# A change to a kernel

A Trainium2 kernel in raw Bass. Each change is traced through the code before it is run; then its result is given, and at the end why.

## The inputs

From the reference program:

~~~python
kernel_name = 'mk_hybrid_d2_jaxref_r8_0c78fb'
~~~

The reference program's inputs, by name, type and shape:

~~~text
L0_attn_a_x: float32 [4, 512, 128]
L0_attn_a_Wq: float32 [4, 128, 128]
L0_attn_a_Wk: float32 [4, 128, 128]
L0_attn_a_Wv: float32 [4, 128, 128]
L0_attn_a_Wo: float32 [4, 128, 128]
L0_attn_a_bo: float32 [4, 128]
L0_attn_a_ln1_g: float32 [4, 128]
L0_attn_a_ln1_b: float32 [4, 128]
L0_attn_a_W1: float32 [4, 128, 512]
L0_attn_a_b1: float32 [4, 512]
L0_attn_a_W2: float32 [4, 512, 128]
L0_attn_a_b2: float32 [4, 128]
L0_attn_a_ln2_g: float32 [4, 128]
L0_attn_a_ln2_b: float32 [4, 128]
L0_attn_b_w_attn: float32 [128, 384]
L0_attn_b_w_proj: float32 [128, 128]
L0_attn_b_embk: float32 [128, 8]
L0_attn_b_embv: float32 [128, 8]
L0_ffn_Wg: float32 [128, 8]
L0_ffn_bg: float32 [8]
L0_ffn_We: float32 [8, 128, 128]
L0_ffn_be: float32 [8, 128]
L1_attn_a_Wq: float32 [128, 128]
L1_attn_a_bq: float32 [128]
L1_attn_a_Wk: float32 [128, 128]
L1_attn_a_bk: float32 [128]
L1_attn_a_Wv: float32 [128, 128]
L1_attn_a_bv: float32 [128]
L1_attn_a_Wo: float32 [128, 128]
L1_attn_a_bo: float32 [128]
L1_attn_a_rel_k_emb: float32 [257, 8]
L1_attn_a_rel_v_emb: float32 [257, 8]
L1_attn_b_Wq: float32 [128, 128]
L1_attn_b_bq: float32 [128]
L1_attn_b_Wk: float32 [128, 128]
L1_attn_b_bk: float32 [128]
L1_attn_b_Wv: float32 [128, 128]
L1_attn_b_bv: float32 [128]
L1_attn_b_k_kernel: float32 [128, 256]
L1_attn_b_k_D: float32 [128]
L1_attn_b_ssm_kernel: float32 [128, 256]
L1_attn_b_D: float32 [128]
L1_attn_b_Wo: float32 [128, 128]
L1_attn_b_bo: float32 [128]
L1_ffn_wqkv: float32 [2, 128, 1536]
L1_ffn_q_scale: float32 [2, 64]
L1_ffn_k_scale: float32 [2, 64]
L1_ffn_wo: float32 [2, 512, 128]
L1_ffn_ln_g: float32 [2, 128]
L1_ffn_ln_b: float32 [2, 128]
L1_ffn_w1: float32 [2, 128, 682]
L1_ffn_b1: float32 [2, 682]
L1_ffn_w2: float32 [2, 341, 128]
L1_ffn_b2: float32 [2, 128]
~~~

## The kernel

This version passes the check below. Parts that the changes do not touch are left out, as marked.

~~~python
from contextlib import ExitStack
import concourse.bass as bass
from concourse import mybir
F32 = mybir.dt.float32
F32R = mybir.dt.float32r
ALU = mybir.AluOpType
ACT = mybir.ActivationFunctionType
AX = mybir.AxisListType
P = 128
C = 4
T = 512
NT = T // P
BANKS = 8
# ... lines 14 to 18 left out
HEADS_R, D_R, QG = 16, 8, 8
GROUPS = T // QG
TILES = C * GROUPS
CHUNKS = TILES // 4
# ... lines 23 to 29 stand in the diff
EV_LO, EV_W = 2 * P, 3 * P
SEG, NEAR_W = 3 * P + QG, 6 * P + QG
EXPERTS = 8
DEPTH_W, HEADS_W, D_W, WIN = 2, 8, 64, 64
# ... lines 34 to 37 left out
def columns(parts):
    at, out = 0, {}
    for name, width in parts:
        out[name] = (at, width)
        at += width
# ... lines 43 to 52 stand in the diff
WE, WE_W = columns([("experts", EXPERTS * P), ("gate", EXPERTS), ("be", P), ("bg", EXPERTS)])
WR, WR_W = columns([("q", 128), ("k", 128), ("v", 128), ("o", 128), ("bq", 1), ("bk", 1), ("bv", 1), ("bo", 1)])
WW, WW_W = columns([
# ... lines 56 to 63 left out
    def __init__(self, kind, n, k, load, stream, norm, updated, shift, affine, rotations, weighed, c=0, w=0, i=0, half=0, which=0, conv=0,
                 x="", pt=0, hp=0, src="", via="", dst="", gain=None, table=None, name="", u=0, tile=None):
# ... lines 66 to 68 left out
        self.affine, self.rotations, self.weighed = affine, rotations, weighed
        self.c, self.w, self.i = c, w, i
        self.half, self.which, self.conv = half, which, conv
        self.x, self.pt, self.hp = x, pt, hp
        self.src, self.via, self.dst = src, via, dst
# ... lines 74 to 115 left out
    banks, before, newest = [], [], [-1] * BANKS
    state = {"tile": 0, "stream": 0, "load": -1, "pool": range(BANKS)}
    lane_norm, lane_shift, lane_stream = [-1] * C, [-1] * C, [0] * C
    def add(kind, load=None, **more):
# ... lines 120 to 394 left out
        self.which, self.G, self.g = which, G, G % BATCH
        self.at = which * TILES + G
        self.batch = G // BATCH
# ... lines 398 to 405 left out
def hybrid_network(nc, ins, scratch, out):
    plan, released, bank_of, tile_before = make_plan()
    ctx = ExitStack()
    with ctx:
        def sb(name, shape, dtype=F32):
            return ctx.enter_context(nc.sbuf_tensor(name, shape, dtype))
        sems = {}
        def sem(name):
            if name not in sems:
                sems[name] = ctx.enter_context(nc.semaphore(name))
            return sems[name]
        bank = [ctx.enter_context(nc.psum_tensor(f"bank{b}", [P, T], F32)) for b in range(BANKS)]
# ... lines 418 to 423 left out
        shifted = sb("shifted", [P, C, T])
        const = sb("const", [P, CONST_W])
        slots = [sb(f"slot{s}", [P, SLOT]) for s in range(2)]
        with nc.sbuf_tensor("table", [P, 8192], F32) as table:
# ... lines 428 to 431 left out
        exact = sb("exact", [P, EXACT_W], F32R)
# ... lines 433 to 437 left out
        def carve(*shape):
            size = 1
            for s in shape:
                size *= s
            a = place[0][:, cursor[0]:cursor[0] + size]
            cursor[0] += size
            assert cursor[0] <= place[1], cursor[0]
            if len(shape) == 1:
                return a
            names = "abcde"[:len(shape)]
            return a.rearrange(f"p ({' '.join(names)}) -> p {' '.join(names)}",
                               **{n: s for n, s in zip(names[1:], shape[1:])})
# ... lines 450 to 453 left out
        PA = carve(3, LOC, 256)
        TA = carve(2, 2, T)
# ... lines 456 to 460 left out
        CN = carve(2, NB_A, LOC, 2, DH_A)
# ... lines 462 to 470 left out
        GL, GE, GG = carve(16, 8), carve(16, 8), carve(16, 8)
# ... lines 472 to 477 left out
        cursor[0] = 0
        place = [low, LOW]
# ... lines 480 to 486 stand in the diff
        cursor[0], place = 0, [halves, WORK_W - LOW]
        A4, AX4 = carve(2, 2, T), carve(2, 2, T)
        B4 = carve(2, T)
        EK_HI, EK_LO = carve(ET_W), carve(ET_W)
        place = [work, WORK_W]
        key_table = work[:, LOW + 2048:LOW + 2048 + ET_W]
# ... lines 493 to 497 left out
        at = WR_W + 2048 + T
# ... lines 499 to 501 left out
        PR = [PR3[:, 0], PR3[:, 1], PR3[:, 2], slots[1][:, WR_W + 2048:WR_W + 2048 + T]]
# ... lines 503 to 507 left out
        PW = carve(3, 4, 256)
# ... lines 509 to 515 left out
        rotary = table[:, 6144:8192].rearrange("p (a t) -> p a t", a=4)
# ... lines 517 to 524 left out
        inverse_dft = table[:, NT * 2 * DFT:NT * 2 * DFT + 2 * FT * T].rearrange("p (a t) -> p a t", a=2 * FT)
        token_io = squared[:, :, :].rearrange("p c (a f) -> p c a f", a=NT)
        token_out = centered[:, :, :].rearrange("p c (a f) -> p c a f", a=NT)
# ... lines 528 to 533 stand in the diff
            a, w = table_[name]
            s = slots[step.load % 2]
            return s[:, a + lo:a + lo + (w if width is None else width)]
# ... lines 537 to 544 stand in the diff
            return bank[bank_of[k]]
        block = ctx.enter_context(nc.Block())
        def source_ready(eng, s, c):
# ... lines 548 to 553 left out
        def reached(eng, name, count):
            if not isinstance(count, int) or count > 0:
                eng.wait_ge(sem(name), count)
        def score_columns(t):
            return t.nk * P if t.which or t.g < 4 else (t.nk - 1) * P + (t.g + 1) * QG
        def core_steps(which):
            for T_ in range(0, STEPS, 2):
                def st(work_, lag, T_=T_):
                    if 0 <= T_ - lag < TILES:
                        work_(Tile(which, T_ - lag))
                yield T_, st
        def batch_after(T_, lag):
            k, rest = divmod(T_ - lag, BATCH)
            return k if rest == 0 and 0 <= k < BATCHES else None
# ... lines 568 to 572 left out
        def _(sp):
# ... lines 574 to 577 left out
            def tables(s):
                if s.which < 2:
                    w = s.which
                    if w == 1:
                        sp.wait_ge(sem("r_head_copied"), BATCHES)
                        sp.wait_ge(sem("r_key_halves"), 2)
# ... lines 584 to 586 left out
                    if w == 0:
                        sp.dma_start(ET8[0:D_R, first:first + rows], embk).then_inc(sem("embk_loaded"), 16)
                    else:
                        for at in (P - 1, SEG + QG - 1):
                            sp.dma_start(ET8[0:D_R, at:at + rows], embk).then_inc(sem("embk_loaded"), 16)
                    sp.dma_start(padded[0:first, :], bc(embv[0:1, :], [first, D_R])).then_inc(sem("embv_padded"), 16)
                    sp.dma_start(padded[first:first + rows, :], embv).then_inc(sem("embv_padded"), 16)
# ... lines 594 to 597 left out
                    if w == 1:
                        sp.dma_start(VT, bass.AP(padded.tensor, EV_LO * D_R, [[4 * D_R, P], [D_R, 4], [1, D_R]])).then_inc(sem("embv_staged"), 16)
                        sp.dma_start(end_left, bass.AP(padded.tensor, 0, [[0, P], [1, D_R]])).then_inc(sem("embv_staged"), 16)
                        sp.dma_start(end_right, bass.AP(padded.tensor, (2 * T - 2) * D_R, [[0, P], [1, D_R]])).then_inc(sem("embv_staged"), 16)
                        relative = scratch[0]
                        sp.wait_ge(sem("embv_relative"), 2)
# ... lines 604 to 606 left out
                        sp.wait_ge(sem("embk_near"), 1)
                    else:
                        sp.wait_ge(sem("embk_widened"), 3)
                    wide = ET_W if w == 0 else NEAR_W
# ... lines 611 to 619 left out
                    else:
                        sp.wait_ge(sem("embv_relative_kept"), 32)
# ... lines 622 to 626 left out
                else:
                    sp.wait_ge(sem("r_head_copied"), 2 * BATCHES)
                    sp.dma_start(table[:, 6144:8192], ins["rotary"]).then_inc(sem("rotary_loaded"), 16)
                    sp.dma_start(table[:, 0:6144], ins["dft"]).then_inc(sem("dft_loaded"), 16)
            def weights(s):
                if s.load >= 2:
                    sp.wait_ge(sem("stream_done"), stage_ends[s.load - 2])
                src = ins["w" + s.name]
                sp.dma_start(slots[s.load % 2][:, 0:src.shape[1]], src).then_inc(sem(f"slot{s.load % 2}_loaded"), 16)
            def w_rotate(s):
                sp.wait_ge(sem("w_sin"), s.n + 1)
                step = D_W // 2
                for a in range(0, P, step):
                    to = a ^ step
                    sp.dma_start(R2[to:to + step, s.n % 3, :], RS[a:a + step, s.n % 3, :]).then_inc(sem(f"w_swapped{s.n % 3}"), 16)
            def enter(s):
                x = ins["x"][s.c].rearrange("(a p) f -> p a f", p=P)
                sp.dma_start(token_io[:, s.c], x).then_inc(sem(f"x_loaded{s.c}"), 16)
            def leave(s):
                sp.wait_ge(sem("token_out_done"), s.n + 1)
# ... lines 647 to 652 stand in the diff
                if s.kind == "w_rotate" and s.load + 1 in loads and loads[s.load + 1] not in order:
                    order.append(loads[s.load + 1])
                if s.kind in ("weights", "tables", "leave", "w_rotate") and s not in order:
# ... lines 656 to 658 left out
            sp.wait_ge(sem("out_written"), 16 * C)
        @block.tensor
        def _(pe):
# ... lines 662 to 666 left out
            def mm(o, l, r, start=True, stop=True):
                return pe.matmul(o, l, r, start=start, stop=stop)
# ... lines 669 to 680 left out
            def norm_mean(s):
                source_ready(pe, s, s.c)
                mm(take(s.k)[:, :], k_("mean"), streams[s.src][:, s.c, :]).then_inc(tile_full, 1)
            def norm_scale(s):
                pe.wait_ge(sem("norm_squared"), s.n + 1)
                mm(take(s.k)[:, :], k_("mean"), squared[:, s.c, :]).then_inc(tile_full, 1)
# ... lines 687 to 697 left out
            def a_context(s):
# ... lines 699 to 706 left out
                for u in range(1, NB_A):
                    dst = o[0:64, (u - 1) * 65:u * 65]
# ... lines 709 to 771 left out
            def gate(s):
                o = take(s.k)
                for c in range(C):
                    pe.wait_ge(sem("norm_done"), C * s.norm + c + 1)
                    for a in range(NT):
                        dst = o[:, (c * NT + a) * 8:(c * NT + a + 1) * 8]
# ... lines 778 to 808 left out
            def core(s):
# ... lines 810 to 813 left out
                pe.wait_ge(sem("r_constants"), 1)
# ... lines 815 to 821 left out
                def spread(t):
                    if t.g % 4 == 0:
# ... lines 824 to 828 left out
                        rows_ = A4 if s.which == 0 else AX4
                        for half in range(2):
                            to = QG * D_R * (1 - half)
# ... lines 832 to 843 left out
                def scores(t):
# ... lines 845 to 857 left out
                    if s.which == 0:
                        last = mm(o[:, (t.nk - 1) * P:t.nk * P], exact_("causal_query"),
# ... lines 860 to 866 stand in the diff
                        last = pe.transpose(o[:, b * P:(b + 1) * P], PR[t.G % 4][:, b * P:(b + 1) * P], ident)
                    last.then_inc(sem("r_turned"), 1)
                def embedded(t):
                    pe.wait_ge(sem("r_turn_copied"), t.at + 1)
                    if t.G % QUAD == 0:
                        reached(pe, "r_chosen", t.at // QUAD - 1)
# ... lines 873 to 877 left out
                    for j, b in enumerate(blocks):
                        apart, first = b - t.block + 1, (P - QG - QG * t.g) * D_R
                        if b < 0:
                            rows_ = k_("zeros")
                        elif s.which and t.block < 2:
                            rows_ = near_right[apart][:, first:first + QG * D_R]
                        else:
                            rows_ = value_table[:, P * D_R * apart + first:P * D_R * apart + first + QG * D_R]
                        for part in range(2):
                            to = 64 * (j % 2) + 32 * part
                            own = slice(QG // 2 * (1 - part), QG // 2 * (2 - part))
                            by_head = o[to:to + 32].rearrange("p (h q) -> p h q", h=HEADS_R)
                            last = mm(by_head[:, :, own], rows_[:, 32 * part:32 * part + 32],
                                      PT[:, t.slot, max(b, 0), :, t.cols][:, :, own],
# ... lines 892 to 897 stand in the diff
                        return
                    lane, block = divmod(k, NT)
                    nk = NT if s.which else block + 1
                    two = sorted((2 * k % 3, (2 * k + 1) % 3))
                    moving = PT[:, two[0]:two[1] + 1:two[1] - two[0]]
# ... lines 903 to 909 stand in the diff
                                      start=((b, i) == steps[0]), stop=((b, i) == steps[-1]))
                        if (b, i) == steps[-1]:
                            last.then_inc(sem("r_values"), 1)
                def fold(T_):
                    for half, lag in enumerate(FOLDS[s.which]):
                        k = batch_after(T_, lag)
                        if k is None:
                            continue
                        pe.wait_ge(sem("r_chosen"), (base + BATCH * k + QG * (half + 1)) // QUAD)
# ... lines 919 to 925 left out
                        else:
                            pe.wait_ge(sem("r_diagonal"), min(CHUNKS * 2, CHUNKS + (T_ - 4) // 4 + 1))
                            reached(pe, "r_position_copied", 4 * folds_before(s.which, T_))
                            for i in range(4):
                                for to in range(C):
                                    last = mm(bank[6][32 * to:32 * to + 32, 0:64], k_("fold")[:, 32 * i:32 * i + 32],
                                              WB[:, half, C * i + to, :], start=(i == 0), stop=(i == 3))
                        last.then_inc(sem("r_folded"), 1)
                for T_, st in core_steps(s.which):
                    st(scores, SCORES)
                    st(scores, SCORES - 1)
# ... lines 937 to 942 stand in the diff
                        values(T_)
                        values(T_ + 1)
                        fold(T_)
                        values(T_ + 2)
                        values(T_ + 3)
                pe.wait_ge(sem("r_head_copied"), BATCHES * (s.which + 1))
                if s.which:
                    pe.wait_ge(sem("r_position_added"), 2 * BATCHES)
            def r_out(s):
                o = take(s.k)[:, :]
                mm(o, wt(s, WR, "o"), centered[:, s.c, :]).then_inc(tile_full, 1)
            def w_rotate(s):
                pe.wait_ge(sem("shift_done"), C * s.shift + s.c + 1)
                mm(take(s.k)[:, :], wt(s, WW, s.x, s.pt * P, P), shifted[:, s.c, :]).then_inc(tile_full, 1)
            def w_length(s):
                pe.wait_ge(sem("w_squared"), s.n + 1)
                mm(take(s.k)[:, :], k_("pair_ones"), SQW[:, s.which, :]).then_inc(tile_full, 1)
            def w_value(s):
                mm(take(s.k)[:, :], shifted[:, s.c, s.i * P:(s.i + 1) * P], wt(s, WW, "v")).then_inc(tile_full, 1)
            def w_scores(s):
                pe.wait_ge(sem("w_scaled"), 8 * (s.n // 8) + 2 * s.hp + 2)
                banks = [take(s.k + a) for a in range(2)]
                for u in range(2):
                    i = s.i + u
                    lo = 0 if i else WIN
                    for a in range(2):
                        rows_ = slice(D_W * a, D_W * a + D_W)
# ... lines 970 to 1076 left out
        def _(act):
# ... lines 1078 to 1080 left out
            def copy(dst, src):
                return act.activation(dst, src, ACT.Identity)
# ... lines 1083 to 1111 left out
            def a_turn(s):
                i = s.i % 2
                src, dst = full(s.k), TA[:, i, 0, :]
                if s.w:
                    copy(dst, src[:, :]).then_inc(sem("a_turned_act"), 1)
# ... lines 1117 to 1119 left out
            def a_heads(s):
                act.wait_ge(sem("a_valued"), (NT - 1) * (s.n + 1))
                copy(AT, tile_of(s.tile.k)[:, :]).then_inc(sem("a_heads"), 1)
# ... lines 1123 to 1131 left out
            def gate_turn(s):
                for c in range(C):
                    copy(GST[0:8, c * T:(c + 1) * T], full(s.k + c)[0:8, :]).then_inc(sem("gate_turned"), 1)
# ... lines 1135 to 1149 left out
            def core(s):
                def turned(t):
                    act.wait_ge(sem("r_turned"), t.at + 1)
                    m = t.G // QG
                    if t.G % QG == 0 and m >= 3:
                        act.wait_ge(sem("r_values"), BATCHES * s.which + (m - 3) // 2 + 1)
                    copy(PT[:, t.slot, 0:t.nk, :, t.cols].rearrange("p b h q -> p b q h"),
                         bank[2 + t.G % 2][:, 0:t.nk * P].rearrange("p (b q h) -> p b q h", b=t.nk, q=QG))\
                        .then_inc(sem("r_turn_copied"), 1)
                def exps(t):
# ... lines 1160 to 1171 stand in the diff
                full(s.k)
                act.activation(SQW[:, s.which, :], tile_of(s.k)[:, :], ACT.Square).then_inc(sem("w_squared"), 1)
            def w_length(s):
# ... lines 1175 to 1181 left out
            def w_value(s):
                copy(VW[:, s.c % 2, s.i, :], full(s.k)[:, :]).then_inc(sem("w_v_copied"), 1)
            def w_exps(s):
                small = small_w[:, s.n % 4]
                for u in range(2):
                    lo = 64 if s.i + u else P
                    for a in range(2):
                        row = PW[:, s.n % 3, 2 * u + a, lo:256]
                        one = 2 * u + a
                        act.wait_ge(sem("w_scored"), 4 * s.n + one + 1)
# ... lines 1192 to 1196 left out
            def w_turn(s):
                copy(*turned_columns(s, 0, full(s.k))).then_inc(sem("w_turned_act"), 1)
            def w_heads(s):
                act.wait_ge(sem("w_valued"), s.n + 1)
                copy(AW[:, s.hp, :], tile_of(s.tile.k)[:, :]).then_inc(sem("w_heads_copied"), 1)
# ... lines 1202 to 1206 left out
            def h_kernels(s):
                act.wait_ge(tile_full, s.k + 1)
                copy(KNT[:, :, 0:TAPS], tile_of(s.k)[:, :].rearrange("p (a t) -> p a t", a=2)).then_inc(sem("h_taps"), 1)
                for v in range(2):
                    for part in range(2):
                        copy(SPEC[:, v, part, :], full(s.k + 1 + 2 * v + part)[:, 0:DFT]).then_inc(sem("h_spectra"), 1)
            def h_project(s):
                act.activation(KH[:, s.c, :], full(s.k)[:, :], ACT.Identity, bias=wt(s, WH, "bk")).then_inc(sem("h_projected"), 1)
                act.activation(VH[:, s.c, :], full(s.k + 1)[:, :], ACT.Identity, bias=wt(s, WH, "bv")).then_inc(sem("h_projected"), 1)
                act.activation(QH[:, s.c, :], full(s.k + 2)[:, :], ACT.Identity, bias=wt(s, WH, "bq")).then_inc(sem("h_projected"), 1)
            def h_turn(s):
                copy(KTH[:, s.n % 2, :, :].rearrange("p a t -> p (a t)"), full(s.k)[:, :]).then_inc(sem("h_turned"), 1)
            def h_forward(s):
                for part in range(2):
                    copy(XH[:, s.n % 2, part, :], full(s.k + part)[:, 0:DFT]).then_inc(sem("h_transformed"), 1)
# ... lines 1222 to 1231 left out
        def _(dve):
            chain = [0]
            def link(instruction):
                chain[0] += 1
                instruction.then_inc(sem("vector_chain"), 1)
                dve.wait_ge(sem("vector_chain"), chain[0])
# ... lines 1238 to 1240 left out
            def tables(s):
                if s.which == 2:
                    return
                if s.which == 0:
                    lo, hi = T - P, T
                    dve.wait_ge(sem("embk_loaded"), 16)
                    dve.tensor_copy(ET8[:, 0:lo], bc(ET8[:, lo:lo + 1], [D_R, lo])).then_inc(sem("embk_widened"), 1)
# ... lines 1248 to 1250 left out
                    link(dve.tensor_tensor(ET8[:, lo:2 * T - 1], ET8[:, lo:2 * T - 1], bc(ET8[:, 0:1], [D_R, 2 * T - 1 - lo]), ALU.subtract))
                    dve.memset(ET8[:, 0:lo], 0.0).then_inc(sem("embk_widened"), 1)
                    return
                dve.wait_ge(sem("embv_staged"), 48)
                row = [P, 4, D_R]
# ... lines 1256 to 1262 stand in the diff
                right, left = P - 1, SEG + QG - 1
                fills = ((right + rows, SEG, right + rows - 1), (SEG, left, left), (0, right, left), (left + rows, NEAR_W + QG - 1, left + rows - 1))
                for lo, hi, one in fills:
                    link(dve.tensor_copy(ET8[:, lo:hi], bc(ET8[:, one:one + 1], [D_R, hi - lo])))
                for lo, hi, one in ((0, right + rows, right + rows), (left, NEAR_W + QG - 1, SEG)):
                    link(dve.tensor_tensor(ET8[:, lo:hi], ET8[:, lo:hi], bc(ET8[:, one:one + 1], [D_R, hi - lo]), ALU.subtract))
# ... lines 1269 to 1274 left out
            def add_residual(s, k, stream, bias=None):
                o = full(k)[:, :]
                if bias is None:
                    step = dve.tensor_tensor(stream[:, s.c, :], o, stream[:, s.c, :], ALU.add)
                else:
                    step = dve.scalar_tensor_tensor(out=stream[:, s.c, :], in0=o, scalar=bias, in1=stream[:, s.c, :],
# ... lines 1281 to 1290 left out
            def norm_scale(s):
                dst = streams[s.dst][:, s.c, :]
# ... lines 1293 to 1297 left out
                else:
                    dve.tensor_tensor(dst, centered[:, s.c, :], squared[:, s.c, :], ALU.mult).then_inc(sem("norm_done"), 1)
# ... lines 1300 to 1303 left out
            def a_project(s):
                b = s.c % 2
                dve.wait_ge(sem("a_rounded"), 2 * s.n + 1)
                dve.scalar_tensor_tensor(out=Q_BOTH[:, b, :], in0=whole_words(Q_HI[:, b, :]), scalar=k_("low_rows"),
                                         in1=full(s.k)[:, :], op0=ALU.mult, op1=ALU.add).then_inc(sem("a_q_split"), 1)
# ... lines 1309 to 1331 left out
            def a_context(s):
# ... lines 1333 to 1335 left out
                own = CN[0:64, s.c % 2, 1:8, :, 1, :]
# ... lines 1337 to 1358 left out
            def a_weigh(s):
                dve.wait_ge(sem("a_exp"), s.n + 1)
                dve.reciprocal(small_a[:, 8 + s.i % 4, 0:LOC], small_a[:, 4 + s.i % 4, 0:LOC]).then_inc(sem("a_inverted"), 1)
# ... lines 1362 to 1365 left out
            def gate(s):
                v = "p (t e) -> p t e"
                wide = [P, 16, EXPERTS]
# ... lines 1369 to 1372 left out
                dve.tensor_tensor(GL, GG, bc(gmax.unsqueeze(2), wide), ALU.subtract).then_inc(sem("gate_shifted"), 1)
# ... lines 1374 to 1378 left out
                other, own = bc(GG.unsqueeze(2), square), bc(GG.unsqueeze(3), square)
# ... lines 1380 to 1382 left out
                link(dve.tensor_tensor(CEQ, CEQ, bc(k_("lower").unsqueeze(1), [P, 16, 64]), ALU.mult))
# ... lines 1384 to 1388 left out
                dve.tensor_tensor(GS, GL, bc(gsum2.unsqueeze(2), wide), ALU.mult).then_inc(sem("gate_done"), 1)
            def expert(s):
                if s.half == 0 and s.c == 0:
                    dve.wait_ge(sem("gate_done"), s.n // (2 * C) + 1)
                for e in range(EXPERTS):
                    for a in range(2):
# ... lines 1395 to 1398 left out
                        if e == 0:
                            step = dve.tensor_scalar(acc, o, share, None, ALU.mult)
                        else:
                            dve.wait_ge(sem("expert_scaled"), 16 * s.n + 2 * (e - 1) + a + 1)
                            step = dve.scalar_tensor_tensor(out=acc, in0=o, scalar=share, in1=acc, op0=ALU.mult, op1=ALU.add)
                        step.then_inc(sem("expert_scaled"), 1)
            def expert_out(s):
# ... lines 1406 to 1413 stand in the diff
                dve.tensor_tensor(EK_LO, key_table, whole_words(EK_HI), ALU.subtract).then_inc(sem("r_key_halves"), 1)
            def r_project(s):
                if s.which == 0:
# ... lines 1417 to 1422 stand in the diff
                link(dve.tensor_copy(QR_HI[:, s.c, :].bitcast(F32R), whole))
                dve.tensor_tensor(QR_LO[:, s.c, :], whole, QR_HI[:, s.c, :], ALU.subtract).then_inc(sem("r_q_copied"), 1)
                dve.wait_ge(sem("r_keys_copied"), C * s.which + s.c + 1)
                scalar, op = (float(D_R) ** -0.5, ALU.mult) if s.which == 0 else (wt(s, WR, "bk"), ALU.add)
# ... lines 1427 to 1438 stand in the diff
                        return
                    dve.wait_ge(sem("r_embedded"), t.at // QUAD + 1)
                    if t.G % QG == 0:
                        reached(dve, "r_folded", 2 * BATCHES * s.which + 2 * (t.batch - 1) + half + 1 if t.batch else 0)
                    four = slice(QG * (t.G % QG), QG * (t.G % QG + QUAD))
                    own = k_("own_query").rearrange("p (h q) -> p h q", h=HEADS_R)
# ... lines 1445 to 1460 left out
                def position_copy(T_):
                    for half, lag in enumerate(FOLDS[s.which]):
                        k = batch_after(T_, lag + 2)
                        if s.which == 0 or k is None:
                            continue
                        dve.wait_ge(sem("r_folded"), 2 * BATCHES + folds_before(s.which, T_))
                        if k == 0 and half == 0:
                            dve.wait_ge(sem("r_heads_cleared"), 1)
# ... lines 1469 to 1477 stand in the diff
                        dve.scalar_tensor_tensor(out=heads, in0=PH[rows_, :, :], scalar=EVC[rows_, side:side + 1], in1=heads,
                                                 op0=ALU.add, op1=ALU.add).then_inc(sem("r_position_added"), 1)
                        dve.wait_ge(sem("r_position_added"), folds_before(1, T_))
                def head_copy(T_):
                    k = batch_after(T_, VALUES + QG)
# ... lines 1483 to 1508 stand in the diff
                t = 0 if s.x == "q" else 2
                if s.n == 0:
                    dve.wait_ge(sem("rotary_loaded"), 16)
                reached(dve, "w_scaled", s.n - 2)
                dve.wait_ge(sem("w_squared"), s.n + 1)
                dve.scalar_tensor_tensor(out=R1[:, s.n % 3, :], in0=full(s.k)[:, :], scalar=wt(s, WW, s.x + "s"),
                                         in1=rotary[:, t, :], op0=ALU.mult, op1=ALU.mult).then_inc(sem("w_cos"), 1)
                dve.scalar_tensor_tensor(out=RS[:, s.n % 3, :], in0=full(s.k)[:, :], scalar=wt(s, WW, s.x + "s"),
                                         in1=rotary[:, t + 1, :], op0=ALU.mult, op1=ALU.mult).then_inc(sem("w_sin"), 1)
            def w_scale(s):
                dve.wait_ge(sem("w_added"), s.n + 1)
                dve.wait_ge(sem("w_inverse"), s.n + 1)
                dve.scalar_tensor_tensor(out=(QW if s.x == "q" else KW)[:, s.pt, :], in0=RNW[:, s.which, :], scalar=1e12,
                                         in1=R1[:, s.n % 3, :], op0=ALU.min, op1=ALU.mult).then_inc(sem("w_scaled"), 1)
            def w_scores(s):
                small = small_w[:, s.n % 4]
                banks = [full(s.k + a) for a in range(2)]
                for u in range(2):
                    lo = 64 if s.i + u else P
                    for a in range(2):
                        one = 2 * u + a
# ... lines 1530 to 1536 left out
            def w_weigh(s):
                dve.wait_ge(sem("w_exp"), s.n + 1)
                dve.reciprocal(small_w[:, s.n % 4, 8:12], small_w[:, s.n % 4, 4:8]).then_inc(sem("w_inverted"), 1)
            def w_out(s):
                add_residual(s, s.k, inner)
            def w_mlp(s):
                for j in range(HT_W):
                    o = full(s.k + 2 * j + 1)[:, :]
                    dve.wait_ge(sem("w_gelu"), HT_W * s.n + j + 1)
                    dve.scalar_tensor_tensor(out=HW[:, s.n % 2, j, :], in0=o, scalar=wt(s, WW, "b1a", j, 1),
                                             in1=GW[:, s.n % 2, j, :], op0=ALU.add, op1=ALU.mult).then_inc(sem("w_gated"), 1)
# ... lines 1548 to 1576 left out
        def _(pool):
# ... lines 1578 to 1603 left out
            def gate(s):
                if s.n == 0:
                    pool.wait_ge(sem("value_table"), 32)
                    rows_ = value_table.rearrange("p (x d) -> p x d", d=D_R)
                    pool.tensor_tensor(rows_, rows_, bc(far_before[:, 0:D_R].unsqueeze(1), [P, EV_W, D_R]), ALU.subtract)\
                        .then_inc(sem("value_table_relative"), 1)
            def core(s):
# ... lines 1611 to 1613 left out
                def spread(t):
# ... lines 1615 to 1626 left out
                    elif s.which:
# ... lines 1628 to 1631 left out
                        wide = [P, 4 * QG, C, HEADS_R // C]
# ... lines 1633 to 1635 left out
                def lane_values(T_):
# ... lines 1637 to 1642 left out
                    if lane:
                        pool.wait_ge(sem("r_values"), BATCHES * s.which + NT * lane)
                    for i in range(4):
                        dst = VS[:, :, :, i, D_R * i:D_R * i + D_R].rearrange("p b s d -> p (b s) d")
# ... lines 1647 to 1649 left out
                        else:
                            step = pool.tensor_tensor(dst, src, bc(far_before[:, 0:D_R].unsqueeze(1), [P, 4 * NT, D_R]), ALU.add)
                        step.then_inc(sem("r_values_spread"), 1)
# ... lines 1653 to 1658 left out
            def a_weigh(s):
                lo = 0 if s.w else P
                pool.wait_ge(sem("a_inverted"), s.n + 1)
                row = PA[:, s.i % 3, :, lo:256]
                pool.tensor_tensor(row, row, bc(small_a[:, 8 + s.i % 4, 0:LOC].unsqueeze(2), [P, LOC, 256 - lo]), ALU.mult)\
                    .then_inc(sem("a_weighed"), 1)
            def w_weigh(s):
                pool.wait_ge(sem("w_inverted"), s.n + 1)
                row = PW[:, s.n % 3, :, 64:256]
                pool.tensor_tensor(row, row, bc(small_w[:, s.n % 4, 8:12].unsqueeze(2), [P, 4, 192]), ALU.mult).then_inc(sem("w_weighed"), 1)
# ... lines 1669 to 1679 left out
            for s in plan:
                if s.kind in parts:
                    parts[s.kind](s)
# ... lines 1683 to 1696 stand in the diff
    put("spread_mask", p[:, None] // D_R == np.arange(HEADS_R)[None, :])
    x = np.arange(192)[None, :]
    put("repeat", (p[:, None] % D_R == x % D_R) & (x // 64 == 1))
    put("diag_query", p[:, None] % 64 // D_R == p[None, :] // HEADS_R)
    put("causal_query", p[:, None] == p[None, :] // HEADS_R)
# ... lines 1702 to 1722 left out
    rotary = np.stack([cos * scale, sin * scale, cos / scale, sin / scale], 1).reshape(P, 4 * T).astype(np.float32)
    theta = np.pi * (np.arange(DFT) + 0.5) / DFT
    turn = np.arange(T)[:, None] * theta[None, :]
    forward = np.concatenate([np.cos(turn), -np.sin(turn)], 1).reshape(NT, P, 2 * DFT).transpose(1, 0, 2)
# ... lines 1727 to 1733 stand in the diff
    def pack(name, names, width, parts):
        a = np.zeros((P, width), np.float32)
        for key, value in parts.items():
            at, w = names[key]
            value = value.reshape(value.shape[0], -1)
# ... lines 1739 to 1803 left out
~~~

## The check

Each version is built for the chip and then run in the instruction-level simulator with its race detector on. The run must end, and the outputs must be finite and agree with the reference within bounds. A version can fail by a data race, a semaphore race, a deadlock, NaN or inf, wrong values, a read of memory that it has not written, or a refusal by the build. The simulator fills memory that was never written with NaN and refuses most reads of bytes that still belong to an earlier tile.

## Change 1, to the kernel above

~~~diff
--- before.py
+++ after.py
@@ -23,7 +23,7 @@
 BATCH = 16
 BATCHES = TILES // BATCH
 SCORES, TURN, EMBED, CHOSEN, QUAD = 6, 8, 12, 14, 4
-FOLDS, VALUES = ((24, 28), (20, 28)), 24
+FOLDS, VALUES, INVERSE = ((24, 28), (24, 28)), 24, 22
 STEPS = TILES + BATCH + 2
 assert STEPS % 2 == 0
 ET_W = 2 * T - QG
@@ -43,10 +43,10 @@
     return out, at
 CONST, CONST_W = columns([
     ("ident", 128), ("mean", 128), ("ones", 128), ("pair_ones", 128), ("own_query", 128), ("fold", 128),
-    ("zeros", 64), ("spread_mask", 16), ("repeat", 192), ("causal_query", 128), ("causal_rows", 248), ("diag_query", 128), ("local_mask", 256),
-    ("low_rows", 1), ("swap_mask", 64), ("window_mask", 192), ("linear_mask", 64), ("lower", 64), ("eps", 4)])
-EXACT_W = sum(CONST[name][1] for name in ("repeat", "causal_query", "causal_rows"))
-WORK_W, LOW = 23328, 16168
+    ("zeros", 64), ("spread_mask", 16), ("diag_query", 128), ("local_mask", 256),
+    ("head_rows", 128), ("swapped_rows", 128), ("row_query", 8), ("low_rows", 1), ("swap_mask", 64), ("window_mask", 192), ("linear_mask", 64), ("lower", 64), ("eps", 4)])
+EXACT, EXACT_W = columns([("repeat", 192), ("causal_query", 128), ("causal_rows", 248)])
+WORK_W, LOW = 23776, 16616
 WA, WA_W = columns([
     ("q_loc", 128), ("k_loc", 128), ("qkv", 256), ("o", 128), ("w1", HID_A), ("w2", HID_A),
     ("bo", 1), ("g1", 1), ("b1n", 1), ("b1", 4), ("b2", 1), ("g2", 1), ("b2n", 1)])
@@ -480,7 +480,8 @@
         QR_HI, QR_LO = squared, inner
         VR = normed[:, :, :].rearrange("p c (a f) -> p c a f", a=NT)
         PR3 = carve(3, T)
-        NBR, RSR, RIR = carve(4), carve(8), carve(8)
+        NBR, RSR, RIR = carve(4), carve(2, BATCH), carve(BATCH)
+        SPREAD_INVERSE, INVERSE_SUMS = carve(P), carve(2, P)
         VS = carve(NT, 4, 4, 32)
         PT = carve(3, NT, HEADS_R, QG * QG)
         PH, EVC = carve(C, 64), carve(3)
@@ -528,6 +529,7 @@
         def k_(name):
             a, w = CONST[name]
             return const[:, a:a + w]
+        exact_staged = shifted[:, :, :].rearrange("p c t -> p (c t)")[:, 0:EXACT_W]
         ident = k_("ident")
         eps_col = k_("eps")
         def wt(step, table_, name, lo=0, width=None):
@@ -537,8 +539,8 @@
         def bc(ap, shape):
             return ap.broadcast_to(shape)
         def exact_(name):
-            a, w = CONST[name]
-            return exact[:, a - CONST["repeat"][0]:a - CONST["repeat"][0] + w]
+            a, w = EXACT[name]
+            return exact[:, a:a + w]
         def whole_words(ap):
             return ap.bitcast(F32)
         def tile_of(k):
@@ -647,6 +649,7 @@
                 sp.dma_start(out[s.c].rearrange("(a p) f -> p a f", p=P), token_out[:, s.c])\
                     .then_inc(sem("out_written"), 16)
             sp.dma_start(const[:, :], ins["const"]).then_inc(sem("const_loaded"), 16)
+            sp.dma_start(exact_staged, ins["exact"]).then_inc(sem("exact_loaded"), 16)
             order = [s for s in plan if s.kind == "enter"] + [s for s in plan if s.kind == "weights"][:2]
             loads = {s.load: s for s in plan if s.kind == "weights"}
             for s in plan:
@@ -860,7 +863,7 @@
                                   exact_("causal_rows")[:, P - QG - QG * t.g:2 * P - QG - QG * t.g], start=False)
                     last.then_inc(sem("r_scores"), 1)
                 def turn(t):
-                    pe.wait_ge(sem("r_normal"), t.at + 1)
+                    pe.wait_ge(sem("r_exp"), t.at + 1)
                     reached(pe, "r_turn_copied", t.at - 1)
                     o = bank[2 + t.G % 2]
                     for b in range(t.nk):
@@ -892,6 +895,16 @@
                                       start=(j < 2), stop=(j + 2 >= len(blocks)))
                     if t.G % QUAD == QUAD - 1:
                         last.then_inc(sem("r_embedded"), 1)
+                def inverse(T_):
+                    k = batch_after(T_, INVERSE)
+                    if k is None:
+                        return
+                    pe.wait_ge(sem("r_inverse_spread"), BATCHES * s.which + k + 1)
+                    reached(pe, "r_head_copied", BATCHES * s.which + k)
+                    last = mm(bank[7][:, P:2 * P], k_("head_rows"), SPREAD_INVERSE)
+                    if s.which:
+                        last = mm(bank[7][:, 2 * P:3 * P], k_("swapped_rows"), SPREAD_INVERSE)
+                    last.then_inc(sem("r_inverse"), 1)
                 def values(T_):
                     k, part = divmod(T_ - VALUES, BATCH)
                     if not (0 <= k < BATCHES and part < QG):
@@ -903,7 +916,7 @@
                     steps = [(b, i) for b in range(nk) for i in range(4)]
                     if part == 0:
                         pe.wait_ge(sem("r_values_spread"), 4 * (C * s.which + lane) + 4)
-                        reached(pe, "r_head_copied", BATCHES * s.which + k)
+                        pe.wait_ge(sem("r_inverse_copied"), BATCHES * s.which + k + 1)
                     for b, i in steps[-(-part * len(steps) // QG):-(-(part + 1) * len(steps) // QG)]:
                         for strip in range(4):
                             last = mm(bank[7][32 * strip:32 * strip + 32, 0:P], VS[:, b, strip, i, :], moving[:, :, b, 4 * strip + i, :],
@@ -937,6 +950,7 @@
                     st(spread, SCORES - 2)
                     st(turn, TURN)
                     st(turn, TURN - 1)
+                    inverse(T_)
                     if T_ % QUAD == 0:
                         for j in range(QUAD):
                             st(embedded, EMBED - j)
@@ -1160,12 +1174,21 @@
                     act.wait_ge(sem("r_max"), t.at + 1)
                     n = score_columns(t)
                     act.activation(PR[t.G % 4][:, 0:n], bank[t.G % 2][:, 0:n], ACT.Exp, bias=NBR[:, t.G % 4:t.G % 4 + 1],
-                                   accum_out=RSR[:, t.G % 8:t.G % 8 + 1]).then_inc(sem("r_exp"), 1)
+                                   accum_out=RSR[:, t.batch % 2, t.g:t.g + 1]).then_inc(sem("r_exp"), 1)
+                def inverse(T_):
+                    k = batch_after(T_, INVERSE)
+                    if k is None:
+                        return
+                    act.wait_ge(sem("r_inverse"), BATCHES * s.which + k + 1)
+                    reached(act, "r_head_copied", BATCHES * s.which + k)
+                    copy(INVERSE_SUMS[:, 0:1 + s.which, :], bank[7][:, P:(2 + s.which) * P].rearrange("p (a t) -> p a t", a=1 + s.which))\
+                        .then_inc(sem("r_inverse_copied"), 1)
                 for T_, st in core_steps(s.which):
                     st(exps, SCORES)
                     st(exps, SCORES - 1)
                     st(turned, TURN)
                     st(turned, TURN - 1)
+                    inverse(T_)
             def w_rotate(s):
                 if s.c == 0 and s.pt == 0 and s.x == "q":
                     act.wait_ge(sem("norm_done"), C * (s.norm + 1))
@@ -1256,7 +1279,7 @@
                 dve.tensor_tensor(VT_LEFT, VT, bc(end_left.unsqueeze(1), row), ALU.subtract).then_inc(sem("embv_relative"), 1)
                 dve.tensor_tensor(VT_RIGHT, VT, bc(end_right.unsqueeze(1), row), ALU.subtract).then_inc(sem("embv_relative"), 1)
                 for a, end in enumerate((end_left, end_right)):
-                    link(dve.tensor_tensor(PH[:, 0, 0:D_R], end, k_("repeat")[:, 64:64 + D_R], ALU.mult))
+                    link(dve.tensor_tensor(PH[:, 0, 0:D_R], end, whole_words(exact_("repeat"))[:, 64:64 + D_R], ALU.mult))
                     link(dve.tensor_reduce(out=EVC[:, a:a + 1], in_=PH[:, 0, 0:D_R], axis=AX.X, op=ALU.add))
                 dve.wait_ge(sem("embk_loaded"), 48)
                 rows = 2 * P + 1
@@ -1406,8 +1429,8 @@
                 add_residual(s, s.k, outer)
             def r_tables(s):
                 if s.which == 0:
-                    a = CONST["repeat"][0]
-                    dve.tensor_copy(exact[:, :], const[:, a:a + EXACT_W]).then_inc(sem("r_constants"), 1)
+                    dve.wait_ge(sem("exact_loaded"), 16)
+                    dve.tensor_copy(exact[:, :], exact_staged).then_inc(sem("r_constants"), 1)
                 dve.wait_ge(sem("key_table"), 16 * 2 * QG * (s.which + 1))
                 dve.tensor_copy(EK_HI, key_table).then_inc(sem("r_key_halves"), 1)
                 dve.wait_ge(sem("r_key_halves"), 2 * s.which + 1)
@@ -1417,6 +1440,7 @@
                     whole = full(s.k)[:, :]
                 else:
                     if s.c == 0:
+                        link(dve.tensor_tensor(EVC[:, 0:2], EVC[:, 0:2], bc(wt(s, WR, "bv"), [P, 2]), ALU.add))
                         dve.tensor_scalar(EVC[:, 2:3], wt(s, WR, "bq"), float(D_R) ** -0.5, None, ALU.mult).then_inc(sem("r_bias_scaled"), 1)
                     dve.wait_ge(sem("r_q_whole"), s.c + 1)
                     whole = centered[:, s.c, :]
@@ -1427,12 +1451,16 @@
                 dve.scalar_tensor_tensor(out=KR_LO[:, s.c, :], in0=tile_of(s.k + 1)[:, :], scalar=scalar,
                                          in1=whole_words(KR_HI[:, s.c, :]), op0=op, op1=ALU.subtract).then_inc(sem("r_keys_split"), 1)
             def core(s):
-                def normal(t):
-                    inverse = RIR[:, t.G % 8:t.G % 8 + 1]
-                    row = PR[t.G % 4][:, 0:score_columns(t)]
-                    dve.wait_ge(sem("r_exp"), t.at + 1)
-                    link(dve.reciprocal(inverse, RSR[:, t.G % 8:t.G % 8 + 1]))
-                    dve.tensor_scalar(row, row, inverse, None, ALU.mult).then_inc(sem("r_normal"), 1)
+                def inverse(T_):
+                    k = batch_after(T_, INVERSE)
+                    if k is None:
+                        return
+                    dve.wait_ge(sem("r_exp"), s.which * TILES + BATCH * (k + 1))
+                    reached(dve, "r_inverse", BATCHES * s.which + k)
+                    link(dve.reciprocal(RIR, RSR[:, k % 2, :]))
+                    wide = [P, BATCH, QG]
+                    dve.tensor_tensor(SPREAD_INVERSE.rearrange("p (t q) -> p t q", q=QG), bc(RIR.unsqueeze(2), wide),
+                                      bc(k_("row_query").unsqueeze(1), wide), ALU.mult).then_inc(sem("r_inverse_spread"), 1)
                 def chosen(t):
                     half = t.G // QG % 2
                     if t.G % QUAD:
@@ -1469,9 +1497,12 @@
                         lane, block = divmod(k, NT)
                         to = block * P + 64 * half
                         rows_ = slice(32 * lane, 32 * lane + 32)
+                        dve.wait_ge(sem("r_inverse_copied"), BATCHES + k + 1)
+                        dve.wait_ge(sem("r_head_copied"), BATCHES + sum(VALUES + QG + BATCH * one < T_ for one in range(BATCHES)))
                         for one in range(C):
-                            copied = dve.tensor_copy(PH[rows_, one, :], bank[6][32 * one:32 * one + 32, 0:64])
-                            copied.then_inc(sem("r_position_copied"), 1)
+                            own = slice(32 * one, 32 * one + 32)
+                            dve.tensor_tensor(PH[rows_, one, :], bank[6][own, 0:64], INVERSE_SUMS[own, 1, 64 * half:64 * half + 64], ALU.mult)\
+                                .then_inc(sem("r_position_copied"), 1)
                         dve.wait_ge(sem("r_position_copied"), 4 * folds_before(1, T_))
                         side = 0 if block >= 2 else 1
                         heads = centered[rows_, :, to:to + 64]
@@ -1483,26 +1514,29 @@
                     if k is None:
                         return
                     dve.wait_ge(sem("r_values"), BATCHES * s.which + k + 1)
+                    dve.wait_ge(sem("r_inverse_copied"), BATCHES * s.which + k + 1)
                     if s.which == 0:
                         dve.wait_ge(sem("r_folded"), 2 * k + 2)
                     lane, block = divmod(k, NT)
                     places = [(0, 0, P)] if halves_of(k)[0] == 0 else [(0, 64, 64), (64, 0, 64)]
                     for to, src, n in places:
                         dst, o = centered[:, lane, block * P + to:block * P + to + n], bank[7][:, src:src + n]
+                        weigh = INVERSE_SUMS[:, 0, to:to + n]
                         if s.which == 0:
-                            last = dve.tensor_copy(dst, o)
+                            last = dve.tensor_tensor(dst, o, weigh, ALU.mult)
                         else:
-                            last = dve.scalar_tensor_tensor(out=dst, in0=o, scalar=wt(s, WR, "bv"), in1=dst, op0=ALU.add, op1=ALU.add)
+                            weighed = PH.rearrange("p a q -> p (a q)")[:, to:to + n]
+                            link(dve.tensor_tensor(weighed, o, weigh, ALU.mult))
+                            last = dve.tensor_tensor(dst, dst, weighed, ALU.add)
                     last.then_inc(sem("r_head_copied"), 1)
                 for T_, st in core_steps(s.which):
                     st(chosen, CHOSEN)
                     position_copy(T_)
                     head_copy(T_)
+                    inverse(T_)
                     st(maxima, SCORES)
                     st(maxima, SCORES - 1)
-                    st(normal, SCORES)
                     st(diagonal, SCORES - 2)
-                    st(normal, SCORES - 1)
             def r_out(s):
                 add_residual(s, s.k, outer, wt(s, WR, "bo") if s.which else None)
             def w_rotate(s):
@@ -1683,14 +1717,18 @@
 def shape_constants():
     import numpy as np
     p = np.arange(P)
-    const = np.zeros((P, CONST_W), np.float32)
+    const, exact = np.zeros((P, CONST_W), np.float32), np.zeros((P, EXACT_W), np.float32)
     def put(name, a):
-        at, w = CONST[name]
-        const[:a.shape[0], at:at + w] = a
+        whole, (at, w) = (const, CONST[name]) if name in CONST else (exact, EXACT[name])
+        whole[:a.shape[0], at:at + w] = a
     put("ident", np.eye(P))
     put("mean", np.full((P, P), 1.0 / P))
     put("ones", np.ones((P, P)))
     put("pair_ones", p[:, None] // D_W == p[None, :] // D_W)
+    row = p[:, None] % HEADS_R
+    put("head_rows", row == p[None, :] // D_R)
+    put("swapped_rows", row == C * (p[None, :] % 32 // D_R) + p[None, :] // 32)
+    put("row_query", p[:, None] // HEADS_R == np.arange(QG)[None, :])
     put("low_rows", np.where(p[:, None] % 32 < DH_A, 0.0, -1.0))
     put("own_query", QG - 1 - p[:, None] % 64 // D_R == p[None, :] % QG)
     put("fold", (p[None, :] // 32 == p[None, :] % 32 // D_R) & (p[:, None] % D_R == p[None, :] % D_R))
@@ -1727,7 +1765,7 @@
     inverse = np.concatenate([np.cos(turn).T, -np.sin(turn).T], 0) / DFT
     inverse = inverse.reshape(2 * FT, P, T).transpose(1, 0, 2)
     dft = np.concatenate([forward.reshape(P, -1), inverse.reshape(P, -1)], 1).astype(np.float32)
-    return {"const": const, "rotary": rotary, "dft": dft}
+    return {"const": const, "exact": exact, "rotary": rotary, "dft": dft}
 def lay_out(inputs):
     import numpy as np
     arrays = {}
~~~

### Trace

1. The hunks in order.
- Constants: `INVERSE = 22`; `FOLDS[1]` goes from (20, 28) to (24, 28).
- Columns: three exact tables leave `CONST` for `EXACT`; `head_rows`, `swapped_rows` and `row_query` come in; `WORK_W` and `LOW` grow by 448.
- Carves: `RSR` (2,16), `RIR` 16, `SPREAD_INVERSE` 128, `INVERSE_SUMS` (2,128).
- `exact_staged` is a view of `shifted`; `exact_` is reindexed; SP loads it.
- PE: `turn` waits `r_exp`; new `inverse` into bank 7 columns 128:384; `values` waits `r_inverse_copied`.
- ACT: `accum_out` into the new `RSR`; new `inverse` copy.
- DVE: `repeat` is read from `exact`; `r_tables` reads the staging; `EVC` gains `bv`; `normal` goes and `inverse` comes; `position_copy` and `head_copy` multiply by the sums.
- Host: new masks and the input `exact`.

2. Space. The low carves grow by 24 + 8 + 128 + 256 = 416 words, within the added 448. `const` loses 568 and gains 264 columns, so the net SBUF growth is 448 - 304 = 144 words, or 576 bytes per partition. `SLOT` and other sizes are left out, so no total can be formed. `WORK_W - LOW` remains 7160, so the second region keeps its size.

3. Is the deferred division algebraically right? Row p holds query p//16 and head p%16, as the rearrangement `(b q h)` shows. `SPREAD_INVERSE[p, 8t+q]` is the inverse of row p only where p//16 == q. `head_rows` picks p%16 == m//8, giving output partition m the inverse of head m//8. Values use head `4 * strip + i` at partition 32*strip + 8i + d, whose m//8 is that head. This agrees.

4. `swapped_rows` selects head 4*(m%32//8) + m//32. `fold` places head `C * i + to` at partition 32*to + 8i + d, giving 4i + to. The multiply uses `bank[6][own, 0:64]` and `INVERSE_SUMS[own, 1, ...]` on the same partitions, before the result moves to `rows_`. Columns `64 * half` match `to = block * P + 64 * half`. For swapped slots, `head_copy` takes source `src` but weight `to:to+n`, the destination token order. This is correct.

5. Does `bv` survive? It previously entered once per head copy. It now enters through `EVC[:, 0:2]`, added after normalisation by `position_copy`. Lanes 0..3 cover partitions 0..127, `heads` covers every middle index, and block and half cover the 512 tokens. Both `side` columns receive it, so every element gets it once. Does `tables(1)` write `EVC` before `r_project(1)` reads it? The plan order is left out, and the printed lines do not settle it.

6. Step timing for batch k. DVE `inverse` runs at T_ = 16k+22 and waits `r_exp` for 16(k+1) tiles. Tile 16k+15 had its maximum and exponent at T_ = 16k+20. For k = 0 this means 16 exponents, needing DVE work only up to T_ = 20. PE then waits the spread, ACT waits `r_inverse`, and PE values begin at T_ = 16k+24 after `r_inverse_copied`. For k = 15 the steps are 262, values 264 to 271, position copies 266 and 270, head copy 272. STEPS is 274, so step 272 exists. No cycle appears here.

7. Buffer reuse. ACT writes `RSR[k%2]` again for tile 16(k+2) at T_ = 16k+38. Its `inverse` at 16k+22 already waited a PE increment that follows DVE's reciprocal. RIR and SPREAD_INVERSE are overwritten after `reached(dve, "r_inverse", ...)` for the prior batch. `link` orders the reciprocal before its broadcast read. The second core continues the `r_inverse_spread`, `r_inverse` and `r_inverse_copied` counts from BATCHES = 16. These closures hold on every schedule.

8. Could bank 7 be overwritten or collide? PE inverse waits for `r_head_copied` of all earlier batches. Its `start=True` clears bits over the bank, but values k-1 ended in the T_ = 16k+12 group. Values k start only after ACT's copy. ACT waits a PE completion that itself follows the previous head copy, so ACT and DVE reads do not overlap. The columns fit 512 FP32 values. The Trainium skill's page "PSUM — Partial Sum Buffer" makes both the bit clearing and same-bank access important; neither crosses an open group here.

9. `INVERSE_SUMS` is rewritten at 16k+38 after `r_head_copied` includes k. On DVE, both position copies precede that head copy and wait for their own completion. `PH` now doubles as scratch in `head_copy`. The preceding position addition is waited; the next position copy at 16(k+1)+26 waits `r_head_copied` for batch k. For split halves, the two products use disjoint columns, and `link` orders each product before its add.

10. Fold move. At T_ = 16k+24 PE folds half 0, DVE copies it at 16k+26, and PE folds half 1 at 16k+28 after `4 * folds_before`. The printed use implies that earlier folds are counted, though the function is left out. `chosen` reuses WB half 0 at 16(k+1)+14 = 16k+30, after the fold at 16k+24. Half 1 is reused at 16k+38 after 16k+28. The old delay of 20 was not needed for this reuse.

11. What did `normal` protect? Transposes now read what ACT wrote, ordered by `r_exp`. ACT rewrites PR for tile n at the step of n+6 or n+5, after having waited `r_turned` for tile n-4. Stale causal columns remain the zeros that g < 4 wrote into all four slots. NBR is reused after four tiles: DVE's maximum follows scores in bank G%2, whose reuse should need exponent n-2. The exact score wait is left out, so that closure is conditional.

12. Operands. Position multiplication has one PSUM and one SBUF input; head multiplication has the same form. The later scratch add has two SBUF inputs from partition 0. SPREAD's two inputs both start at partition 0. `EVC` and `bv` do too. The Trainium skill's "VectorE: DVE Perf Modes" warns about two SBUF inputs in different quadrants, and none of the new instructions has them.

13. Staging. SP writes `shifted` at startup, and `r_tables(0)` waits `exact_loaded` to 16. The printed instructions that read `shifted` by name are in the W part, after R. Left-out earlier writers cannot be checked. `repeat` contains 0 and 1, so an F32R write and whole-word read retain it. `tables(1)` depends on staging issued after core 0's head copies, so `exact` was written first.

14. No printed fault remains. The riskiest new access is the bank 7 inverse output with its `INVERSE_SUMS` copy. It is closed by PE's `reached(pe, "r_head_copied", ...)` and by `pe.wait_ge(sem("r_inverse_copied"), ...)` before values. Residual doubt lies in the unseen plan order for EVC and `shifted`, and the score wait that indirectly protects NBR. The forecast is a pass.

Verdict before the run: it passes the check (chance of passing: 77 in 100).

### Result

The version passed the check.

## Why change 1 passed

A near version failed with a data race:

~~~text
PsumBankConflict: PSUM bank conflict (core 0): PE WRITE(bank7) and the earlier Activation READ(bank7) both use PSUM bank 7, partitions 0-31, and nothing orders them: the earlier instruction is Activation instruction #712 and engine PE is only synchronized with Activation instructions through #707.
Prior Instruction I-24375 : ACT Activation wait:S[r_inverse]>=1 out=[dt.float32@low_set+1716:[[16616, 128], [1, 128]]] in=[dt.float32@bank7_set+128:[[512, 128], [1, 128]], 0, 1, 0] func=ActivationFunctionType.Identity  update:S[r_inverse_copied]++1
[cut]
~~~

From that version to this one:

~~~diff
--- before.py
+++ after.py
@@ -897,9 +897,9 @@
                         last.then_inc(sem("r_embedded"), 1)
                 def inverse(T_):
-                    k = batch_after(T_, INVERSE + 2)
+                    k = batch_after(T_, INVERSE)
                     if k is None:
                         return
                     pe.wait_ge(sem("r_inverse_spread"), BATCHES * s.which + k + 1)
-                    reached(pe, "r_inverse_copied", BATCHES * s.which + k)
+                    reached(pe, "r_head_copied", BATCHES * s.which + k)
                     last = mm(bank[7][:, P:2 * P], k_("head_rows"), SPREAD_INVERSE)
                     if s.which:
@@ -917,5 +917,5 @@
                     if part == 0:
                         pe.wait_ge(sem("r_values_spread"), 4 * (C * s.which + lane) + 4)
-                        reached(pe, "r_head_copied", BATCHES * s.which + k)
+                        pe.wait_ge(sem("r_inverse_copied"), BATCHES * s.which + k + 1)
                     for b, i in steps[-(-part * len(steps) // QG):-(-(part + 1) * len(steps) // QG)]:
                         for strip in range(4):
@@ -1177,5 +1177,5 @@
                                    accum_out=RSR[:, t.batch % 2, t.g:t.g + 1]).then_inc(sem("r_exp"), 1)
                 def inverse(T_):
-                    k = batch_after(T_, INVERSE + 2)
+                    k = batch_after(T_, INVERSE)
                     if k is None:
                         return
@@ -1534,8 +1534,8 @@
                     position_copy(T_)
                     head_copy(T_)
+                    inverse(T_)
                     st(maxima, SCORES)
                     st(maxima, SCORES - 1)
                     st(diagonal, SCORES - 2)
-                    inverse(T_)
             def r_out(s):
                 add_residual(s, s.k, outer, wt(s, WR, "bo") if s.which else None)
~~~

The fragile spot is bank 7, which now holds two things: head values in columns 0 to 127, written by PE and read by DVE, and the inverse sums from column 128, written by PE and read by ACT. Disjoint columns give no protection. The PSUM skill page says ordering must go by bank and quadrant, and the message applies the same rule to `bank7`.

The passing version orders the hand-over to the values with `pe.wait_ge(sem("r_inverse_copied"), BATCHES * s.which + k + 1)` at `part == 0`. PE's first value matmul therefore follows ACT's copy. After that, `reached(pe, "r_head_copied", BATCHES * s.which + k)` puts the next inverse matmul behind DVE's read of the previous batch.

In the near version, `values` waited, beside `r_values_spread`, only `reached(pe, "r_head_copied", BATCHES * s.which + k)`, which asks for nothing when k = 0 in the first core. The cited ACT instruction waits `r_inverse` >= 1 and reads `bank7_set+128`, so it is that batch's copy. The message names the write as `PE WRITE(bank7)` on partitions 0-31. That fits the first value matmul, whose strip 0 writes those partitions; the next inverse matmul in that version waits `r_inverse_copied`. PE was synchronized with ACT only through #707, while the read is #712.

The trace in hindsight. The forecast was right. Step 8 decided it: "Values k start only after ACT's copy" is the order whose absence the near run reports, and it also covers DVE's reads. Recounted and correct: 144 words or 576 bytes, steps 262, 264 to 271, 266, 270 and 272, `STEPS` = 274, and reuse at 16k+30 and 16k+38. 

Steps 5, 10, 11 and 13 rested partly on left-out lines: plan order for `EVC`, `folds_before`, the score wait behind NBR, and earlier users of `shifted`. The pass settles these for the checker; it says nothing about the chip.

To carry over. When a new producer and reader are placed in unused columns of a PSUM bank, check that the bank's next writer on another engine waits for the new reader's completion, the first batch included, since two engines' unordered accesses to disjoint columns of one bank and quadrant still conflict.
